# A change to a kernel

A Trainium2 kernel in raw Bass. Each change is traced through the code before it is run; then its result is given, and at the end why.

## The inputs

From the reference program:

~~~python
kernel_name = 'mk_macaron_d1_jaxref_r8_bf0d4b'
_drawn_inputs = setup_inputs
def setup_inputs(seed: int=0):
    np.random.seed(seed)
    _w = jnp.asarray
    def _L0_attn_setup():
        import jax, jax.numpy as jnp
        import numpy as np
        DIM = 128
        HEADS = 16
        HEAD_DIM = 64
        WINDOW = 64
        key = jax.random.key(seed)
        ks = jax.random.split(key, 9)
        s = lambda fan_in: 1.0 / np.sqrt(fan_in)
        x = jax.random.normal(ks[0], (2, 256, DIM), dtype=jnp.float32)
        W1 = jax.random.uniform(ks[1], (DIM, DIM), jnp.float32, -s(DIM), s(DIM))
        b1 = jax.random.uniform(ks[2], (DIM,), jnp.float32, -s(DIM), s(DIM))
        W2 = jax.random.uniform(ks[3], (DIM, DIM), jnp.float32, -s(DIM), s(DIM))
        b2 = jax.random.uniform(ks[4], (DIM,), jnp.float32, -s(DIM), s(DIM))
        Wg = jax.random.uniform(ks[5], (3 * HEADS * HEAD_DIM, DIM), jnp.float32, -s(DIM), s(DIM))
        bg = jax.random.uniform(ks[6], (3 * HEADS * HEAD_DIM,), jnp.float32, -s(DIM), s(DIM))
        Wo = jax.random.uniform(ks[7], (DIM, HEADS * HEAD_DIM), jnp.float32, -s(HEADS * HEAD_DIM), s(HEADS * HEAD_DIM))
        bo = jax.random.uniform(ks[8], (DIM,), jnp.float32, -s(HEADS * HEAD_DIM), s(HEADS * HEAD_DIM))
        return {'x': x, 'W1': W1, 'b1': b1, 'W2': W2, 'b2': b2, 'Wg': Wg, 'bg': bg, 'Wo': Wo, 'bo': bo}
    _L0_attn_in = _L0_attn_setup()
    def _L0_ffn_setup():
        import jax, jax.numpy as jnp
        import numpy as np
        DIM = 128
        HIDDEN = 384
        SCALE = 1.0 / 127.0
        def _dequant(w_int, dtype):
            return w_int.astype(dtype) * jnp.asarray(SCALE, dtype)
        key = jax.random.key(seed)
        k_x, k_g, k_u, k_d = jax.random.split(key, 4)
        x = jax.random.normal(k_x, (4, 256, DIM), dtype=jnp.float32)
        w_gate = jax.random.randint(k_g, (HIDDEN, DIM), -127, 128, dtype=jnp.int32)
        w_up = jax.random.randint(k_u, (HIDDEN, DIM), -127, 128, dtype=jnp.int32)
        w_down = jax.random.randint(k_d, (DIM, HIDDEN), -127, 128, dtype=jnp.int32)
        return {'x': x, 'w_gate': w_gate, 'w_up': w_up, 'w_down': w_down}
    _L0_ffn_in = _L0_ffn_setup()
    _d = {'L0_attn_x': _L0_attn_in['x'], 'L0_attn_W1': _L0_attn_in['W1'], 'L0_attn_b1': _L0_attn_in['b1'], 'L0_attn_W2': _L0_attn_in['W2'], 'L0_attn_b2': _L0_attn_in['b2'], 'L0_attn_Wg': _L0_attn_in['Wg'], 'L0_attn_bg': _L0_attn_in['bg'], 'L0_attn_Wo': _L0_attn_in['Wo'], 'L0_attn_bo': _L0_attn_in['bo'], 'L0_ffn_w_gate': _L0_ffn_in['w_gate'], 'L0_ffn_w_up': _L0_ffn_in['w_up'], 'L0_ffn_w_down': _L0_ffn_in['w_down']}
    _x0 = _d['L0_attn_x']
    _d['L0_attn_x'] = jax.random.normal(jax.random.fold_in(jax.random.key(seed), 1), (4, 1024, 128), dtype=_x0.dtype)
    del _x0
    return _d
def setup_inputs(seed=0):
    import zlib
    import numpy as np
    out = dict(_drawn_inputs(seed))
    spreads = {}
    factors = {'L0_attn_W1': 8.0,
     'L0_attn_b1': 8.0,
     'L0_attn_W2': 8.0,
     'L0_attn_b2': 8.0,
     'L0_attn_Wg': 8.0,
     'L0_attn_bg': 8.0,
     'L0_attn_Wo': 8.0,
     'L0_attn_bo': 8.0}
    for name, (base, spread) in spreads.items():
        noise = np.random.default_rng([zlib.crc32(name.encode()), seed]).standard_normal(out[name].shape)
        drawn = base * np.exp(spread * noise) if base else spread * noise
        out[name] = jnp.asarray(drawn.astype(out[name].dtype))
    for name, factor in factors.items():
        out[name] = (out[name] * factor).astype(out[name].dtype)
    return out
~~~

## The kernel

This version passes the check below. Parts that the changes do not touch are left out, as marked.

~~~python
from contextlib import ExitStack
import concourse.bass as bass
from concourse import mybir
F32 = mybir.dt.float32
F32R = mybir.dt.float32r
BF16 = mybir.dt.bfloat16
I32 = mybir.dt.int32
ALU = mybir.AluOpType
ACT = mybir.ActivationFunctionType
AX = mybir.AxisListType
P = 128
BANK = 512
MASKED = -3.0e38
EPS = 1e-5
class Tally:
    def __init__(self, sem, events, step=1):
        self.sem, self.events, self.step = sem, list(events), step
        self.per_pass = len(self.events) * step
    def after(self, event, turn):
        return (turn + 1) * self.per_pass + (self.events.index(event) + 1) * self.step
    def before(self, event, turn):
        return turn * self.per_pass + (self.events.index(event) + 1) * self.step
def macaron(nc, x, w1t, b1, w2t, b2, wqkvt, bqk, bv, wot, bo, wgatet, wupt, wdownt, out):
    TOK, D = x.shape
    BATCH, N = 4, TOK // 4
    DH, WINDOW = 64, 64
    PAIRS = wot.shape[0] // P
    TURNS = BATCH * PAIRS
    HID = wgatet.shape[1]
    HB = HID // P
    FS = 1.0 / 127.0
    CH = 512
    CHUNKS = TOK // CH
    CT = CH // P
    assert D == P and N == 1024 and CH == BANK
    STEPS = N // P
# ... lines 37 to 42 left out
    T_LAG, PV_LAG = 3, 5
    HEADS = "AB"
    SCORE = (0, 2)
    TRANSPOSED = (4, 5)
    ATTEND = 6
    MISC = 7
    ATTEND_AT = {5: 0, 7: 1, 1: 2, 3: 3}
    OUTPUTS = {6: "o0", 0: "o1", 2: "o2", 4: "o3"}
    JOBS = {1: "v0", 2: "k0", 3: "v1", 4: "k1", 5: "q0", 6: "q1"}
    FIRST = {"k0": 4, "k1": 5, "q0": 6, "q1": 3}
    JOB_ORDER = list(JOBS.values())
    T_BANK = {"ln1": 1, "ln2": 7}
    DOWN = 0
    WORK = 7
    hidden_keys = [(q * P + WINDOW, w) for q, w in zip(at_step, width)]
    EARLY = [lo >= BANK for lo, _ in hidden_keys]
    with ExitStack() as ctx:
        def sb(name, shape, dt=F32):
            return ctx.enter_context(nc.sbuf_tensor(name, shape, dt))
        def sem(name):
            return ctx.enter_context(nc.semaphore(name))
# ... lines 64 to 71 left out
        bo_row = sb("bo_row", [1, P])
        ones_row = sb("ones_row", [1, P])
        bo_all = sb("bo_all", [P, P])
        wo_sb = sb("wo_sb", [P, PAIRS, P])
# ... lines 76 to 78 left out
        h_sb = sb("h_sb", [P, TOK])
        probs = [sb(f"probs{c}", [P, 2, width[c]]) for c in range(STEPS)]
# ... lines 81 to 84 left out
        recips = sb("recips", [P, STEPS, 2])
        qt = [[sb(f"qt{r}{s}", [P, N], F32R) for s in range(2)] for r in range(2)]
        kt = [[sb(f"kt{r}{s}", [P, N], F32R) for s in range(2)] for r in range(2)]
        wq_sb = sb("wq_sb", [P, PAIRS * P])
        vs = [sb(f"vs{r}", [P, STEPS, P]) for r in range(2)]
        ends = {c: sb(f"ends{c}", [P, 2 * DH]) for c in range(STEPS) if shared[c]}
        vh = sb("vh", [P, STEPS - 1, P])
        attn = sb("attn", [P, STEPS // 2, 2 * P])
        hslot = [sb(f"hslot{r}", [P, N]) for r in range(2)]
        wslot = [sb(f"wslot{r}", [P, 3, P]) for r in range(2)]
        bslot = [sb(f"bslot{r}", [P, 2]) for r in range(2)]
        LNS = ["ln1", "ln2"]
        xn = {"ln1": [sb(f"xn_ln1{k}", [P, CT, D]) for k in range(2)], "ln2": [sb("xn_ln2", [P, CT, D])]}
# ... lines 98 to 100 left out
        veps = {ln: sb(f"veps_{ln}", [P, CT]) for ln in LNS}
        mhalf = sb("mhalf", [P, CT])
        xth = [sb(f"xth{k}", [P, 2, CH], F32R) for k in range(2)]
        gated = sb("gated", [P, HB, CH])
        hidden = [probst[k][:].rearrange("p t q -> p (t q)")[:, 0:HB * CH].rearrange("p (j n) -> p j n", j=HB) for k in range(2)]
        x2t = sb("x2t", [P, CH])
        y1 = sb("y1", [P, CH])
        iload = probs[1][:].rearrange("p h n -> p (h n)").bitcast(I32)
        bvx = vs[0]
        banks = ctx.enter_context(nc.psum_tensor("banks", [P, 8, BANK], F32))
        ints_loaded = sem("ints_loaded")
        x_loaded = [sem(f"x_loaded{k}") for k in range(3)]
        loaded = sem("loaded")
# ... lines 114 to 117 left out
        bq_scaled = sem("bq_scaled")
        bvx_ready = sem("bvx_ready")
        bo_done = sem("bo_done")
        stored = sem("stored")
        idle = sem("idle")
        table = sem("table")
        class Phase:
            pass
        def phase(name, lns):
            t = Phase()
            T = lambda n, ev, step=1: Tally(sem(f"{name}_{n}"), ev, step)
            t.stat = {ln: T(f"stat_{ln}", [f"{s}{k}" for s in "sa" for k in range(CT)]) for ln in lns}
            t.rstd = {ln: T(f"rstd_{ln}", ["e", "r"]) for ln in lns}
            t.norm = {ln: T(f"norm_{ln}", [f"n{k}" for k in range(CT)] if ln == "ln1" else ["n3"]) for ln in lns}
            t.tr = {ln: T(f"tr_{ln}", ["t"]) for ln in lns}
            t.copied = {ln: T(f"copied_{ln}", ["c"]) for ln in lns}
            t.xlo = T("xlo", ["l"])
            t.gu = T("gu", [f"g{j}" for j in range(HB)] + [f"u{j}" for j in range(HB)])
            t.silu = T("silu", [f"g{j}" for j in range(HB)])
            t.hid = T("hid", [f"h{j}" for j in range(HB)])
            t.down = T("down", ["d"])
            t.x1 = T("x1", ["x"])
            t.biased = T("biased", ["b"])
            t.m1 = T("m1", ["m"])
            t.y1 = T("y1", ["y"])
            t.m2 = T("m2", ["m"])
            t.h = T("h", ["h"])
            return t
        pa, pd = phase("a", LNS), phase("d", LNS[:1])
        T = lambda n, ev, step=1: Tally(sem(n), ev, step)
        by_head = [f"{c}{h}" for c in range(STEPS) for h in HEADS]
# ... lines 149 to 156 left out
        def taker(c, g):
            return int(g == 2) if c % 2 else g % 2
# ... lines 159 to 161 left out
        proj_qk = T("proj_qk", ["k0", "k1", "q0", "q1"])
# ... lines 163 to 166 left out
        wo_done = T("wo_done", ["o0", "o1", "o2", "o3"])
        wo_added = T("wo_added", ["o0", "o1", "o2", "o3"])
        halves = T("halves", HEADS, 16)
        slots = T("slots", ["h", "w", "q", "b"], 16)
        credits = {
            "sync": [slots, halves],
            "vector": [masked, maxed, inverted, taken[1], v_done, wo_added, qk_done],
            "scalar": [exped, taken[0], attn_out, qk_high],
            "tensor": [scored, turned, attended, proj_qk, proj_v, wo_done],
            "gpsimd": [normed],
        }
        for t in (pa, pd):
            credits["vector"] += [*t.stat.values(), t.xlo, t.hid, t.x1]
            credits["gpsimd"] += [*t.rstd.values(), t.norm["ln1"], t.biased]
            credits["tensor"] += [*t.tr.values(), t.gu, t.down, t.m1, t.m2]
            credits["scalar"] += [*t.copied.values(), t.silu, t.y1, t.h]
        credits["vector"] += [pa.norm["ln2"]]
        def done(eng, tally, event, t):
            if t >= 0:
                eng.wait_ge(tally.sem, tally.after(event, t))
        def chunk(t):
            return slice(t * CH, (t + 1) * CH)
        def give_credits(eng, name):
            for t in credits[name]:
                eng.sem_inc(t.sem, t.per_pass)
        def half(h):
            return slice(DH * h, DH * h + DH)
        def back(i, c, lag):
            return (i, c - lag) if c >= lag else (i - 1, c - lag + STEPS)
        def two_back(i, c):
            p = c // 2
            return (p - 2, i) if p >= 2 else (p + 2, i - 1)
        def last_pair(i, p):
            return (p - 1, i) if p else (STEPS // 2 - 1, i - 1)
        def job_turn(job, i):
            return i + 1 if job[0] in "kq" else i - 1 if job in ("o1", "o2", "o3") else i
        def runs(job, carry, more):
            return more if job[0] in "kq" else carry or job not in ("o1", "o2", "o3")
        block = ctx.enter_context(nc.Block())
        @block.sync
        def _(sp):
# ... lines 208 to 210 left out
            x_parts = [slice(0, CT), slice(CT, 2 * CT), slice(2 * CT, TOK // P)]
            sp.dma_start(resident[:, x_parts[0], :], x_src[:, x_parts[0], :]).then_inc(x_loaded[0], 16)
            for dst, src in ((iload[:, 0:HID], wgatet), (iload[:, HID:2 * HID], wupt),
                             (iload[:, 2 * HID:3 * HID].rearrange("p (j n) -> p j n", j=HB), wdownt.rearrange("(j p) n -> p j n", p=P))):
                sp.dma_start(dst, src).then_inc(ints_loaded, 16)
            for k in (1, 2):
                sp.dma_start(resident[:, x_parts[k], :], x_src[:, x_parts[k], :]).then_inc(x_loaded[k], 16)
            for dst, src in (
                (w1_sb[:], w1t), (w2_sb[:], w2t), (b1_sb[:], b1), (b2_sb[:], b2),
                (bqk_sb[:], bqk.rearrange("p (g t) -> p g t", t=2)), (bv_sb[:], bv),
                (wo_sb[:], wot.rearrange("(g p) n -> p g n", p=P)), (bo_row[:], bo), (wq_sb[:], wqkvt[:, 0:PAIRS * P]),
            ):
                sp.dma_start(dst, src).then_inc(loaded, 16)
            w_src = wqkvt.rearrange("p (t g n) -> p t g n", t=3, n=P)
            def load_slots(n, r):
                h_at = sp.snap((n // PAIRS) * N) if not isinstance(n, int) else 0
                g_at = sp.snap(n % PAIRS) if not isinstance(n, int) else n
                if not isinstance(n, int):
                    sp.wait_ge(proj_v.sem, proj_v.after("v1", n - 2))
                    sp.wait_ge(qk_done.sem, qk_done.after("q1", n - 2))
                if not (isinstance(n, int) and n == 0):
                    sp.wait_ge(slots.sem, slots.after("b", n - 1))
                sp.dma_start(hslot[r][:], h_sb[:, bass.ds(h_at, N)]).then_inc(slots.sem, 16)
                sp.dma_start(wslot[r][:, 1:3, :].unsqueeze(2), w_src[:, 1:3, bass.ds(g_at, 1), :]).then_inc(slots.sem, 16)
                sp.dma_start(wslot[r][:, 0:1, :], wq_sb[:].rearrange("p (g n) -> p g n", n=P)[:, bass.ds(g_at, 1), :]).then_inc(slots.sem, 16)
                sp.dma_start(bslot[r][:].unsqueeze(1), bqk_sb[:, bass.ds(g_at, 1), :]).then_inc(slots.sem, 16)
            sp.wait_ge(bq_scaled, 2)
            sp.wait_ge(pa.h.sem, pa.h.after("h", N // CH - 1))
            load_slots(0, 0)
            load_slots(1, 1)
            def value_halves(n, r):
                sp.wait_ge(v_done.sem, v_done.after("v1", n))
                sp.wait_ge(attended.sem, attended.after(STEPS // 2 - 1, n - 1))
                for h in range(2):
                    sp.dma_start(vh[half(h), :, half(h)], vs[r][0:DH, 1:STEPS, half(h)]).then_inc(halves.sem, 16)
            sp.wait_ge(zeroed, 1)
            sp.wait_ge(pa.h.sem, pa.h.after("h", CHUNKS - 1))
            with sp.Fori(0, TURNS // 2 - 1) as i:
                for r in range(2):
                    value_halves(i * 2 + r, r)
                    load_slots(i * 2 + 2 + r, r)
            for r in range(2):
                value_halves(TURNS - 2 + r, r)
            out_dst = out.rearrange("(k p) d -> p k d", p=P)
            with sp.Fori(0, CHUNKS) as t:
                at = sp.snap(t * CT)
                sp.wait_ge(pd.x1.sem, pd.x1.after("x", t))
                sp.dma_start(out_dst[:, bass.ds(at, CT), :], resident[:, bass.ds(at, CT), :]).then_inc(stored, 16)
            sp.wait_ge(stored, 16 * CHUNKS)
        @block.gpsimd
        def _(pool):
# ... lines 262 to 271 left out
            def rstd_of(ph, ln, t):
                done(pool, ph.stat[ln], f"a{CT - 1}", t)
                done(pool, ph.norm[ln], "n3", t - 3)
                pool.sem_inc(idle, 1)
                nc.gpsimd.tensor_scalar(veps[ln][:], mv[ln][t % 3][:, :, 1], EPS, None, ALU.add).then_inc(ph.rstd[ln].sem, 1)
                done(pool, ph.rstd[ln], "e", t)
                nc.gpsimd.tensor_tensor(rstd[ln][t % 3][:], veps[ln][:], mhalf[:], ALU.pow).then_inc(ph.rstd[ln].sem, 1)
            def layernorm(ph, t):
                done(pool, ph.rstd["ln1"], "r", t)
                done(pool, ph.tr["ln1"], "t", t - 2)
                pool.sem_inc(idle, 1)
                for k in range(CT):
                    nc.gpsimd.tensor_scalar(xn["ln1"][t % 2][:, k, :], xres[:, t * CH + k * D:t * CH + (k + 1) * D], mv["ln1"][t % 3][:, k, 0:1],
                                            rstd["ln1"][t % 3][:, k:k + 1], ALU.subtract, ALU.mult).then_inc(ph.norm["ln1"].sem, 1)
            def add_bias(t):
                if t == 0:
                    pool.wait_ge(bo_done, 2)
                done(pool, pa.norm["ln2"], "n3", t)
                here = xres[:, chunk(t)].rearrange("p (k d) -> p k d", d=D)
                nc.gpsimd.tensor_tensor(here, here, bo_all[:].unsqueeze(1).to_broadcast([P, CT, P]), ALU.add).then_inc(pa.biased.sem, 1)
            def feed_forward(ph):
                for t in range(3):
                    rstd_of(ph, "ln1", t)
                    if t < 2:
                        layernorm(ph, t)
                if ph is pa:
                    nc.gpsimd.memset(vh[:], 0.0).then_inc(zeroed, 1)
                for t in range(CHUNKS + 2):
                    if ph is pa and 0 <= t - 2 < CHUNKS:
                        rstd_of(pa, "ln2", t - 2)
                    if t + 2 < CHUNKS:
                        layernorm(ph, t + 2)
                    if ph is pa and 0 <= t - 2 < CHUNKS:
                        add_bias(t - 2)
                    if t + 3 < CHUNKS:
                        rstd_of(ph, "ln1", t + 3)
            feed_forward(pa)
            def normalise(c, i):
                pool.wait_ge(inverted.sem, inverted.after(c, i))
                pool.sem_inc(idle, 1)
                for h in range(2):
                    here = probs[c][:, h, 0:fulls[c] * P]
                    last = nc.gpsimd.tensor_scalar(here, here, recips[:, c, h:h + 1], None, ALU.mult)
                    if shared[c]:
                        last = nc.gpsimd.tensor_scalar(ends[c][:, half(h)], probs[c][:, h, fulls[c] * P:width[c]], recips[:, c, h:h + 1], None, ALU.mult)
                    last.then_inc(normed.sem, 1)
# ... lines 318 to 322 left out
        def _(act):
            give_credits(act, "scalar")
            def queries_keys(name, n, r, bank=MISC):
                kind, j = name[0], int(name[1])
                act.wait_ge(proj_qk.sem, proj_qk.after(name, n))
                nc.scalar.activation((qt if kind == "q" else kt)[r][0][:, j * BANK:(j + 1) * BANK], banks[:, bank, :], ACT.Identity,
                                     bias=bslot[r][:, 0:1] if kind == "q" else bslot[r][:, 1:2]).then_inc(qk_high.sem, 1)
            def copy_transposed(ph, ln, t):
                done(act, ph.tr[ln], "t", t)
                if ln == "ln1":
                    done(act, ph.gu, f"u{HB - 1}", t - 2)
                    nc.scalar.activation(xth[t % 2][:, 0, :], banks[:, T_BANK[ln], :], ACT.Copy).then_inc(ph.copied[ln].sem, 1)
                else:
                    done(act, ph.m1, "m", t - 1)
                    nc.scalar.activation(x2t[:], banks[:, T_BANK[ln], :], ACT.Copy).then_inc(ph.copied[ln].sem, 1)
            def silus(ph, t):
                for j in range(HB):
                    done(act, ph.gu, f"g{j}", t)
                    done(act, ph.hid, f"h{j}", t - 1)
                    nc.scalar.activation(gated[:, j, :], banks[:, 1 + j, :], ACT.Silu, scale=FS).then_inc(ph.silu.sem, 1)
            def inner(t):
                done(act, pa.m1, "m", t)
                done(act, pa.m2, "m", t - 1)
                nc.scalar.activation(y1[:], banks[:, T_BANK["ln2"], :], ACT.Silu, bias=b1_sb[:]).then_inc(pa.y1.sem, 1)
            def hidden_state(t):
                done(act, pa.m2, "m", t)
                nc.scalar.activation(h_sb[:, chunk(t)], banks[:, T_BANK["ln2"], :], ACT.Identity, bias=b2_sb[:]).then_inc(pa.h.sem, 1)
            def feed_forward(ph):
                if ph is pa:
                    copy_transposed(ph, "ln1", 0)
                for t in range(CHUNKS + 3):
                    if t < CHUNKS:
                        silus(ph, t)
                    if ph is pa and t == 0:
                        act.wait_ge(bo_done, 1)
                        nc.scalar.activation(bo_all[:], banks[:, WORK, 0:P], ACT.Copy).then_inc(bo_done, 1)
                    if ph is pa and 0 <= t - 3 < CHUNKS:
                        hidden_state(t - 3)
                    if t + 1 < CHUNKS:
                        copy_transposed(ph, "ln1", t + 1)
                    if ph is pa and 0 <= t - 2 < CHUNKS:
                        if t - 2 == CHUNKS - 1:
                            queries_keys("q0", 0, 0, FIRST["q0"])
                        copy_transposed(pa, "ln2", t - 2)
                        if t - 2 == CHUNKS - 2:
                            queries_keys("k0", 0, 0, FIRST["k0"])
                        if t - 2 == CHUNKS - 1:
                            queries_keys("q1", 0, 0, FIRST["q1"])
                        inner(t - 2)
                        if t - 2 == CHUNKS - 2:
                            queries_keys("k1", 0, 0, FIRST["k1"])
                        if t - 2 == CHUNKS - 1:
                            act.wait_ge(pa.y1.sem, pa.y1.after("y", t - 2))
                            nc.scalar.activation(spare[:], b1_sb[:], ACT.Exp, scale=0.0).then_inc(table, 1)
            feed_forward(pa)
            def exps(c, i):
                act.wait_ge(turned.sem, turned.after((c, groups[c] - 1), i - 1))
                for h in range(2):
                    act.wait_ge(maxed.sem, maxed.after(f"{c}{HEADS[h]}", i))
                    src = banks[:, SCORE[h]:SCORE[h] + 2, :].rearrange("p b n -> p (b n)")[:, 0:width[c]]
                    nc.scalar.activation(probs[c][:, h, :], src, ACT.Exp, bias=negmax[:, c, h:h + 1],
                                         accum_out=sums[:, c, h:h + 1]).then_inc(exped.sem, 1)
            def take(c, g, i):
                act.wait_ge(turned.sem, turned.after((c, g), i))
                act.wait_ge(attended.sem, attended.after(*two_back(i, c)))
                w = min(4, turns_in[c] - 4 * g)
                nc.scalar.activation(probst[c // 2 % 2][:, 4 * g:4 * g + w, c % 2 * P:(c % 2 + 1) * P],
                                     banks[:, TRANSPOSED[g % 2], 0:w * P].rearrange("p (t q) -> p t q", q=P), ACT.Copy).then_inc(taken[0].sem, 1)
            def attention_out(p, i):
                act.wait_ge(attended.sem, attended.after(p, i))
                act.wait_ge(wo_done.sem, wo_done.after(f"o{p}", i - 1))
                nc.scalar.activation(attn[:, p, :], banks[:, ATTEND, 0:2 * P], ACT.Copy).then_inc(attn_out.sem, 1)
            def step(c, i, r, carry=True, more=True):
                ti, tc = back(i, c, T_LAG)
                turning = carry or c >= T_LAG
                mine = [g for g in range(groups[tc]) if turning and taker(tc, g) == 0]
                for g in mine:
                    if g < 2:
                        take(tc, g, ti)
                exps(c, i)
                if c in ATTEND_AT and (carry or c >= PV_LAG):
                    for g in mine:
                        if g >= 2:
                            take(tc, g, ti)
                    attention_out(ATTEND_AT[c], i if c >= PV_LAG else i - 1)
                job = JOBS.get(c, "none")
                if job[0] in "kq" and runs(job, carry, more):
                    queries_keys(job, job_turn(job, i), 1 - r if job_turn(job, 0) else r)
                if c not in ATTEND_AT or not (carry or c >= PV_LAG):
                    for g in mine:
                        if g >= 2:
                            take(tc, g, ti)
            for c in range(STEPS):
                step(c, 0, 0, carry=False)
            with act.Fori(0, TURNS // 2 - 1) as i2:
                for c in range(STEPS):
                    step(c, i2 * 2 + 1, 1)
# ... lines 420 to 434 left out
        def _(dve):
# ... lines 436 to 439 left out
            def statistics(ph, ln, t):
                done(dve, ph.norm[ln], "n3", t - 3)
                if ln == "ln2":
                    done(dve, ph.x1, "x", t)
                for k in range(CT):
                    nc.vector.bn_stats(stats[ln][t % 2][:, k, :], xres[:, t * CH + k * D:t * CH + (k + 1) * D]).then_inc(ph.stat[ln].sem, 1)
                done(dve, ph.stat[ln], f"s{CT - 1}", t)
                for k in range(CT):
                    nc.vector.bn_aggr(mv[ln][t % 3][:, k, :], stats[ln][t % 2][:, k, :]).then_inc(ph.stat[ln].sem, 1)
            def layernorm2(t):
                done(dve, pa.tr["ln2"], "t", t - 1)
                done(dve, pa.rstd["ln2"], "r", t)
                for k in range(CT):
                    last = nc.vector.tensor_scalar(xn["ln2"][0][:, k, :], xres[:, t * CH + k * D:t * CH + (k + 1) * D], mv["ln2"][t % 3][:, k, 0:1],
                                                   rstd["ln2"][t % 3][:, k:k + 1], ALU.subtract, ALU.mult)
                last.then_inc(pa.norm["ln2"].sem, 1)
            def low(ph, t):
                done(dve, ph.copied["ln1"], "c", t)
                done(dve, ph.gu, f"u{HB - 1}", t - 2)
                nc.vector.tensor_tensor(xth[t % 2][:, 1, :], banks[:, T_BANK["ln1"], :], xth[t % 2][:, 0, :], ALU.subtract).then_inc(ph.xlo.sem, 1)
            def gate(ph, t):
                for j in range(HB):
                    done(dve, ph.silu, f"g{j}", t)
                    done(dve, ph.gu, f"u{j}", t)
                    done(dve, ph.down, "d", t - 2)
                    nc.vector.tensor_tensor(hidden[t % 2][:, j, :], gated[:, j, :], banks[:, 1 + HB + j, :], ALU.mult).then_inc(ph.hid.sem, 1)
            def residual(ph, t):
                done(dve, ph.down, "d", t)
                here = xres[:, chunk(t)]
                nc.vector.scalar_tensor_tensor(out=here, in0=banks[:, DOWN, :], scalar=0.5 * FS * FS, in1=here,
                                               op0=ALU.mult, op1=ALU.add).then_inc(ph.x1.sem, 1)
            def queries_keys_low(name, n, r, bank=MISC):
                kind, j = name[0], int(name[1])
                dve.wait_ge(qk_high.sem, qk_high.after(name, n))
                high, low = (t[:, j * BANK:(j + 1) * BANK] for t in (qt if kind == "q" else kt)[r])
                nc.vector.scalar_tensor_tensor(out=low, in0=banks[:, bank, :], scalar=bslot[r][:, 0:1] if kind == "q" else bslot[r][:, 1:2],
                                               in1=high, op0=ALU.add, op1=ALU.subtract).then_inc(qk_done.sem, 1)
            def feed_forward(ph):
                if ph is pa:
                    for t in range(3):
                        dve.wait_ge(x_loaded[t], 16)
                        statistics(ph, "ln1", t)
                        if t == 0:
                            dve.wait_ge(ints_loaded, 16 * 3)
                            nc.vector.tensor_copy(wff[:], iload[:, 0:2 * HID].rearrange("p (j n) -> p j n", n=P)).then_inc(weights_ready, 1)
                            nc.vector.tensor_copy(wdn[:], iload[:, 2 * HID:3 * HID].rearrange("p (j n) -> p j n", n=P)).then_inc(weights_ready, 1)
                if ph is pa:
                    low(ph, 0)
                    dve.wait_ge(loaded, 16 * 9)
                    for g in range(PAIRS):
                        nc.vector.tensor_scalar(bvx[:, g, :], bvx[:, g, :], bv_sb[:, g:g + 1], None, ALU.mult).then_inc(bvx_ready, 1)
                    nc.vector.tensor_scalar(bqk_sb[:, :, 0], bqk_sb[:, :, 0], DH ** -0.5, None, ALU.mult).then_inc(bq_scaled, 1)
                    nc.vector.tensor_scalar(wq_sb[:], wq_sb[:], DH ** -0.5, None, ALU.mult).then_inc(bq_scaled, 1)
                for t in range(CHUNKS + 2):
                    if t < CHUNKS:
                        gate(ph, t)
                    if ph is pa and 0 <= t - 2 < CHUNKS:
                        layernorm2(t - 2)
                    if t + 1 < CHUNKS:
                        low(ph, t + 1)
                    if t + 3 < CHUNKS:
                        statistics(ph, "ln1", t + 3)
                    if 0 <= t - 1 < CHUNKS:
                        residual(ph, t - 1)
                        if ph is pa:
                            statistics(pa, "ln2", t - 1)
                        if ph is pa and t == CHUNKS:
                            queries_keys_low("k0", 0, 0, FIRST["k0"])
                            queries_keys_low("k1", 0, 0, FIRST["k1"])
            feed_forward(pa)
            def row_max(c, i):
# ... lines 511 to 513 left out
                for heads in ([slice(0, 2)] if lo < BANK < hi else [slice(0, 1), slice(1, 2)]):
                    here = rows[:, heads, lo:hi]
                    hidden = mask[:, 0:hi - lo].unsqueeze(1).to_broadcast([P, here.shape[1], hi - lo])
                    last = nc.vector.tensor_tensor(here, here, hidden, ALU.add)
                last.then_inc(masked.sem, 1)
                dve.wait_ge(masked.sem, masked.after(c, i))
                for h in range(2):
                    dve.wait_ge(scored.sem, scored.after(f"{c}{HEADS[h]}", i))
                    nc.vector.tensor_reduce(negmax[:, c, h:h + 1], rows[:, h, 0:hi], AX.X, ALU.max, negate=True).then_inc(maxed.sem, 1)
            def invert(c, i):
                dve.wait_ge(exped.sem, exped.after(f"{c}B", i))
                nc.vector.reciprocal(recips[:, c, :], sums[:, c, :]).then_inc(inverted.sem, 1)
            def take(c, g, i):
                dve.wait_ge(turned.sem, turned.after((c, g), i))
                dve.wait_ge(attended.sem, attended.after(*two_back(i, c)))
                w = min(4, turns_in[c] - 4 * g)
                nc.vector.tensor_copy(probst[c // 2 % 2][:, 4 * g:4 * g + w, c % 2 * P:(c % 2 + 1) * P],
                                      banks[:, TRANSPOSED[g % 2], 0:w * P].rearrange("p (t q) -> p t q", q=P)).then_inc(taken[1].sem, 1)
            def values(name, n, r):
                j = int(name[1])
                dve.wait_ge(proj_v.sem, proj_v.after(name, n))
                nc.vector.tensor_copy(vs[r][:, 4 * j:4 * j + 4, :].rearrange("p m d -> p (m d)"), banks[:, MISC, :]).then_inc(v_done.sem, 1)
# ... lines 536 to 544 left out
            def evict(job, i, r, carry, more):
# ... lines 546 to 553 left out
                else:
                    queries_keys_low(job, job_turn(job, i), 1 - r if job_turn(job, 0) else r)
            def step(c, i, r, carry=True, more=True):
                ti, tc = back(i, c, T_LAG)
                turning = carry or c >= T_LAG
                row_max(c, i)
                for g in range(groups[tc]):
                    if turning and taker(tc, g) == 1:
                        take(tc, g, ti)
                job = JOBS.get(c, "none")
                if job[0] == "v":
                    evict(job, i, r, carry, more)
                invert(c, i)
                if c in OUTPUTS:
                    evict(OUTPUTS[c], i, r, carry, more)
                if job[0] in "kq":
                    evict(job, i, r, carry, more)
            queries_keys_low("q0", 0, 0, FIRST["q0"])
            queries_keys_low("q1", 0, 0, FIRST["q1"])
            for c in range(STEPS):
                step(c, 0, 0, carry=False)
            with dve.Fori(0, TURNS // 2 - 1) as i2:
                for c in range(STEPS):
                    step(c, i2 * 2 + 1, 1)
# ... lines 578 to 595 left out
        def _(pe):
# ... lines 597 to 610 left out
            def gate_up(ph, t):
                done(pe, ph.xlo, "l", t)
                for j in range(2 * HB):
                    if j < HB:
                        done(pe, ph.silu, f"g{j}", t - 1)
                    else:
                        done(pe, ph.hid, f"h{j - HB}", t - 1)
                    if ph is pd and t == 0 and 1 + j == ATTEND:
                        pe.wait_ge(wo_added.sem, wo_added.after("o3", TURNS - 1))
                    mm(banks[:, 1 + j, :], wff[:, j, :], xth[t % 2][:, 0, :], start=True, stop=False)
                    mm(banks[:, 1 + j, :], wff[:, j, :], xth[t % 2][:, 1, :], start=False, stop=True).then_inc(ph.gu.sem, 1)
            def down(ph, t):
                done(pe, ph.hid, f"h{HB - 1}", t)
                done(pe, ph.x1, "x", t - 1)
                for k in range(CT):
# ... lines 626 to 628 left out
                    if k == 1 and ph is pa and 0 <= t - 1 < CHUNKS:
                        transposed(pa, "ln2", t - 1)
                last.then_inc(ph.down.sem, 1)
            def inner(t):
                done(pe, pa.copied["ln2"], "c", t)
                mm(banks[:, T_BANK["ln2"], :], w1_sb[:], x2t[:], start=True, stop=True).then_inc(pa.m1.sem, 1)
            def outer(t):
                done(pe, pa.y1, "y", t)
                mm(banks[:, T_BANK["ln2"], :], w2_sb[:], y1[:], start=True, stop=True).then_inc(pa.m2.sem, 1)
            def project(name, n, r, bank=MISC):
                kind, j = name[0], int(name[1])
                if name == "k0":
                    pe.wait_ge(slots.sem, slots.after("b", n))
                w = wslot[r][:, "qkv".index(kind), :]
                bank = banks[:, bank, :]
                if kind != "v":
                    last = mm(bank, w, hslot[r][:, j * BANK:(j + 1) * BANK], start=True, stop=True)
                else:
                    for m in range(4):
                        toks = slice((4 * j + m) * P, (4 * j + m + 1) * P)
                        last = mm(bank[:, m * P:(m + 1) * P], hslot[r][:, toks], w, start=True, stop=True)
                last.then_inc((proj_v if kind == "v" else proj_qk).sem, 1)
            def feed_forward(ph):
                if ph is pa:
                    transposed(ph, "ln1", 0)
                    pe.wait_ge(weights_ready, 2)
                for t in range(CHUNKS + 3):
                    if t < CHUNKS:
                        gate_up(ph, t)
                    if ph is pa and t == 0:
                        pe.wait_ge(loaded, 16 * 9)
                        pe.wait_ge(consts, 2)
                        pe.wait_ge(bvx_ready, PAIRS)
                        for g in range(PAIRS):
                            mm(banks[:, WORK, 0:P], bvx[:, g, :], wo_sb[:, g, :], start=(g == 0), stop=False)
                        mm(banks[:, WORK, 0:P], ones_row[:], bo_row[:], start=False, stop=True).then_inc(bo_done, 1)
                    if ph is pa and t == 2:
                        pe.wait_ge(bo_done, 2)
                    if ph is pa and 0 <= t - 3 < CHUNKS:
                        outer(t - 3)
                    if t + 1 < CHUNKS:
                        transposed(ph, "ln1", t + 1)
                    if 0 <= t - 1 < CHUNKS:
                        down(ph, t - 1)
                        if ph is pa and t == CHUNKS:
                            project("k0", 0, 0, FIRST["k0"])
                    elif ph is pa and 0 <= t - 2 < CHUNKS:
                        project("q0", 0, 0, FIRST["q0"])
                        transposed(pa, "ln2", t - 2)
                        project("q1", 0, 0, FIRST["q1"])
                    if ph is pa and 0 <= t - 2 < CHUNKS:
                        inner(t - 2)
                    if ph is pa and t == CHUNKS:
                        project("k1", 0, 0, FIRST["k1"])
            pe.wait_ge(gp_const, 5)
            feed_forward(pa)
            def misc_read(job, n):
                if job[0] in "kq":
                    pe.wait_ge(qk_done.sem, qk_done.after(job, n))
                else:
                    pe.wait_ge(v_done.sem, v_done.after(job, n))
# ... lines 690 to 755 left out
            def turns_of(c, i, gs):
                for g in gs:
                    if g < groups[c]:
                        turn(c, g, i)
            def step(c, i, r, carry=True, more=True):
                ti, tc = back(i, c, T_LAG)
                turning = carry or c >= T_LAG
                attending = c in ATTEND_AT and (carry or c >= PV_LAG)
                score(c, i, r)
                if turning:
                    turns_of(tc, ti, (0, 1))
                job = JOBS.get(c, "none")
                if c in JOBS and runs(job, carry, more):
                    k = JOB_ORDER.index(job)
                    earlier = [name for name in JOB_ORDER[:k] if runs(name, carry, more)]
                    name, t = (earlier[-1], i) if earlier else (JOB_ORDER[-1], i - 1)
                    misc_read(name, job_turn(name, t))
                    if not carry and k == 0:
                        done(pe, pa.h, "h", CHUNKS - 1)
                    project(job, job_turn(job, i), 1 - r if job_turn(job, 0) else r)
                if turning and attending:
                    turns_of(tc, ti, (2, 3))
                if attending:
                    attend(ATTEND_AT[c], *((i, r) if c >= PV_LAG else (i - 1, 1 - r)))
                if c in OUTPUTS and runs(OUTPUTS[c], carry, more):
                    output(OUTPUTS[c], job_turn(OUTPUTS[c], i))
                if turning and not attending:
                    turns_of(tc, ti, (2, 3))
# ... lines 784 to 804 left out
def kernel(L0_attn_x, L0_attn_W1, L0_attn_b1, L0_attn_W2, L0_attn_b2, L0_attn_Wg, L0_attn_bg, L0_attn_Wo, L0_attn_bo,
# ... lines 806 to 822 left out
    for name, a in arrays.items():
        feed[f"in_{name}"] = np.ascontiguousarray(a)
        args.append(nc.dram_tensor(f"in_{name}", a.shape, mybir.dt.from_np(a.dtype), kind="ExternalInput").ap())
    out = nc.dram_tensor("y", arrays["x"].shape, F32, kind="ExternalOutput").ap()
# ... lines 827 to 830 left out
~~~

## The check

Each version is built for the chip and then run in the instruction-level simulator with its race detector on. The run must end, and the outputs must be finite and agree with the reference within bounds. A version can fail by a data race, a semaphore race, a deadlock, NaN or inf, wrong values, a read of memory that it has not written, or a refusal by the build. The simulator fills memory that was never written with NaN and refuses most reads of bytes that still belong to an earlier tile.

## Change 1, to the kernel above

~~~diff
--- before.py
+++ after.py
@@ -85,13 +85,14 @@
         recips = sb("recips", [P, STEPS, 2])
         qt = [[sb(f"qt{r}{s}", [P, N], F32R) for s in range(2)] for r in range(2)]
         kt = [[sb(f"kt{r}{s}", [P, N], F32R) for s in range(2)] for r in range(2)]
-        wq_sb = sb("wq_sb", [P, PAIRS * P])
+        wq_sb = probs[3][:].rearrange("p h n -> p (h n)")[:, 0:PAIRS * P]
+        wsplit = sb("wsplit", [P, 2, 2, P], F32R)
         vs = [sb(f"vs{r}", [P, STEPS, P]) for r in range(2)]
         ends = {c: sb(f"ends{c}", [P, 2 * DH]) for c in range(STEPS) if shared[c]}
         vh = sb("vh", [P, STEPS - 1, P])
         attn = sb("attn", [P, STEPS // 2, 2 * P])
         hslot = [sb(f"hslot{r}", [P, N]) for r in range(2)]
-        wslot = [sb(f"wslot{r}", [P, 3, P]) for r in range(2)]
+        wslot = [sb("wslot0", [P, 3, P]), sb("wslot1", [P, 1, P])]
         bslot = [sb(f"bslot{r}", [P, 2]) for r in range(2)]
         LNS = ["ln1", "ln2"]
         xn = {"ln1": [sb(f"xn_ln1{k}", [P, CT, D]) for k in range(2)], "ln2": [sb("xn_ln2", [P, CT, D])]}
@@ -101,6 +102,12 @@
         veps = {ln: sb(f"veps_{ln}", [P, CT]) for ln in LNS}
         mhalf = sb("mhalf", [P, CT])
         xth = [sb(f"xth{k}", [P, 2, CH], F32R) for k in range(2)]
+        hsplit = [xth[k][:].rearrange("p a n -> p (a n)") for k in range(2)]
+        wk_raw = vs[1][:].rearrange("p k d -> p (k d)")
+        w_parts = (kt[1], kt[0])
+        h_parts = qt[1]
+        h_dram = nc.dram_tensor("h_split", [P, 2, TOK], F32, kind="Internal").ap()
+        w_dram = nc.dram_tensor("w_split", [P, 2, 2, PAIRS * P], F32, kind="Internal").ap()
         gated = sb("gated", [P, HB, CH])
         hidden = [probst[k][:].rearrange("p t q -> p (t q)")[:, 0:HB * CH].rearrange("p (j n) -> p j n", j=HB) for k in range(2)]
         x2t = sb("x2t", [P, CH])
@@ -121,6 +128,11 @@
         stored = sem("stored")
         idle = sem("idle")
         table = sem("table")
+        w_high = sem("w_high")
+        w_low = sem("w_low")
+        w_stored = sem("w_stored")
+        h_stored = sem("h_stored")
+        first_slot = sem("first_slot")
         class Phase:
             pass
         def phase(name, lns):
@@ -142,6 +154,8 @@
             t.y1 = T("y1", ["y"])
             t.m2 = T("m2", ["m"])
             t.h = T("h", ["h"])
+            t.h_high = T("h_high", ["h"])
+            t.h_low = T("h_low", ["h"])
             return t
         pa, pd = phase("a", LNS), phase("d", LNS[:1])
         T = lambda n, ev, step=1: Tally(sem(n), ev, step)
@@ -167,19 +181,20 @@
         wo_done = T("wo_done", ["o0", "o1", "o2", "o3"])
         wo_added = T("wo_added", ["o0", "o1", "o2", "o3"])
         halves = T("halves", HEADS, 16)
-        slots = T("slots", ["h", "w", "q", "b"], 16)
+        slots = T("slots", ["h", "w", "b"], 16)
+        parts = T("parts", ["h0", "h1", "w"], 16)
         credits = {
-            "sync": [slots, halves],
+            "sync": [slots, parts, halves],
             "vector": [masked, maxed, inverted, taken[1], v_done, wo_added, qk_done],
             "scalar": [exped, taken[0], attn_out, qk_high],
             "tensor": [scored, turned, attended, proj_qk, proj_v, wo_done],
             "gpsimd": [normed],
         }
         for t in (pa, pd):
-            credits["vector"] += [*t.stat.values(), t.xlo, t.hid, t.x1]
+            credits["vector"] += [*t.stat.values(), t.xlo, t.hid, t.x1, t.h_low]
             credits["gpsimd"] += [*t.rstd.values(), t.norm["ln1"], t.biased]
             credits["tensor"] += [*t.tr.values(), t.gu, t.down, t.m1, t.m2]
-            credits["scalar"] += [*t.copied.values(), t.silu, t.y1, t.h]
+            credits["scalar"] += [*t.copied.values(), t.silu, t.y1, t.h, t.h_high]
         credits["vector"] += [pa.norm["ln2"]]
         def done(eng, tally, event, t):
             if t >= 0:
@@ -218,7 +233,7 @@
             for dst, src in (
                 (w1_sb[:], w1t), (w2_sb[:], w2t), (b1_sb[:], b1), (b2_sb[:], b2),
                 (bqk_sb[:], bqk.rearrange("p (g t) -> p g t", t=2)), (bv_sb[:], bv),
-                (wo_sb[:], wot.rearrange("(g p) n -> p g n", p=P)), (bo_row[:], bo), (wq_sb[:], wqkvt[:, 0:PAIRS * P]),
+                (wo_sb[:], wot.rearrange("(g p) n -> p g n", p=P)), (bo_row[:], bo), (wq_sb, wqkvt[:, 0:PAIRS * P]), (wk_raw, wqkvt[:, PAIRS * P:2 * PAIRS * P]),
             ):
                 sp.dma_start(dst, src).then_inc(loaded, 16)
             w_src = wqkvt.rearrange("p (t g n) -> p t g n", t=3, n=P)
@@ -231,13 +246,42 @@
                 if not (isinstance(n, int) and n == 0):
                     sp.wait_ge(slots.sem, slots.after("b", n - 1))
                 sp.dma_start(hslot[r][:], h_sb[:, bass.ds(h_at, N)]).then_inc(slots.sem, 16)
-                sp.dma_start(wslot[r][:, 1:3, :].unsqueeze(2), w_src[:, 1:3, bass.ds(g_at, 1), :]).then_inc(slots.sem, 16)
-                sp.dma_start(wslot[r][:, 0:1, :], wq_sb[:].rearrange("p (g n) -> p g n", n=P)[:, bass.ds(g_at, 1), :]).then_inc(slots.sem, 16)
+                sp.dma_start(wslot[r][:, 2 - 2 * r, :].unsqueeze(1), w_src[:, 2, bass.ds(g_at, 1), :]).then_inc(slots.sem, 16)
                 sp.dma_start(bslot[r][:].unsqueeze(1), bqk_sb[:, bass.ds(g_at, 1), :]).then_inc(slots.sem, 16)
+            def store_rows(t):
+                sp.wait_ge(pa.h_low.sem, pa.h_low.after("h", t))
+                for k in range(2):
+                    sp.dma_start(h_dram[:, k, chunk(t)], h_parts[k][:, t % 2 * CH:(t % 2 + 1) * CH].bitcast(F32)).then_inc(h_stored, 16)
+            def load_parts(n):
+                h_at = sp.snap((n // PAIRS) * N) if not isinstance(n, int) else 0
+                g_at = sp.snap((n % PAIRS) * P) if not isinstance(n, int) else n * P
+                if not isinstance(n, int):
+                    sp.wait_ge(proj_qk.sem, proj_qk.after("q1", n - 1))
+                    sp.wait_ge(parts.sem, parts.after("w", n - 1))
+                for k in range(2):
+                    sp.dma_start(hsplit[k].bitcast(F32), h_dram[:, k, bass.ds(h_at, N)]).then_inc(parts.sem, 16)
+                sp.dma_start(wsplit[:].bitcast(F32), w_dram[:, :, :, bass.ds(g_at, P)]).then_inc(parts.sem, 16)
             sp.wait_ge(bq_scaled, 2)
+            for j, src in enumerate((wq_sb, wk_raw)):
+                sp.dma_start(wslot[0][:, j, :], src[:, 0:P]).then_inc(first_slot, 16)
+            for j in range(2):
+                sp.wait_ge(w_low, j + 1)
+                for k in range(2):
+                    sp.dma_start(w_dram[:, j, k, :], w_parts[j][k][:].bitcast(F32)).then_inc(w_stored, 16)
+            store_rows(0)
+            store_rows(1)
             sp.wait_ge(pa.h.sem, pa.h.after("h", N // CH - 1))
             load_slots(0, 0)
             load_slots(1, 1)
+            for t in range(2, CHUNKS - 2):
+                store_rows(t)
+            sp.wait_ge(pa.gu.sem, pa.gu.after(f"u{HB - 1}", CHUNKS - 1))
+            sp.wait_ge(w_stored, 16 * 4)
+            sp.wait_ge(h_stored, 16 * 2 * (CHUNKS - 2))
+            load_parts(1)
+            for t in range(CHUNKS - 2, CHUNKS):
+                store_rows(t)
+            sp.wait_ge(h_stored, 16 * 2 * CHUNKS)
             def value_halves(n, r):
                 sp.wait_ge(v_done.sem, v_done.after("v1", n))
                 sp.wait_ge(attended.sem, attended.after(STEPS // 2 - 1, n - 1))
@@ -249,6 +293,7 @@
                 for r in range(2):
                     value_halves(i * 2 + r, r)
                     load_slots(i * 2 + 2 + r, r)
+                    load_parts(i * 2 + 2 + r)
             for r in range(2):
                 value_halves(TURNS - 2 + r, r)
             out_dst = out.rearrange("(k p) d -> p k d", p=P)
@@ -347,6 +392,15 @@
             def hidden_state(t):
                 done(act, pa.m2, "m", t)
                 nc.scalar.activation(h_sb[:, chunk(t)], banks[:, T_BANK["ln2"], :], ACT.Identity, bias=b2_sb[:]).then_inc(pa.h.sem, 1)
+                act.wait_ge(pa.h.sem, pa.h.after("h", t))
+                if t >= 2:
+                    act.wait_ge(h_stored, 16 * 2 * (t - 1))
+                nc.scalar.activation(h_parts[0][:, t % 2 * CH:(t % 2 + 1) * CH], h_sb[:, chunk(t)], ACT.Copy).then_inc(pa.h_high.sem, 1)
+            def weight_parts():
+                act.wait_ge(bq_scaled, 2)
+                act.wait_ge(loaded, 16 * 10)
+                for j, src in enumerate((wq_sb, wk_raw)):
+                    nc.scalar.activation(w_parts[j][0][:], src, ACT.Copy).then_inc(w_high, 1)
             def feed_forward(ph):
                 if ph is pa:
                     copy_transposed(ph, "ln1", 0)
@@ -356,6 +410,8 @@
                     if ph is pa and t == 0:
                         act.wait_ge(bo_done, 1)
                         nc.scalar.activation(bo_all[:], banks[:, WORK, 0:P], ACT.Copy).then_inc(bo_done, 1)
+                    if ph is pa and t == 1:
+                        weight_parts()
                     if ph is pa and 0 <= t - 3 < CHUNKS:
                         hidden_state(t - 3)
                     if t + 1 < CHUNKS:
@@ -365,6 +421,7 @@
                             queries_keys("q0", 0, 0, FIRST["q0"])
                         copy_transposed(pa, "ln2", t - 2)
                         if t - 2 == CHUNKS - 2:
+                            act.wait_ge(w_stored, 16 * 4)
                             queries_keys("k0", 0, 0, FIRST["k0"])
                         if t - 2 == CHUNKS - 1:
                             queries_keys("q1", 0, 0, FIRST["q1"])
@@ -413,6 +470,8 @@
                         if g >= 2:
                             take(tc, g, ti)
             for c in range(STEPS):
+                if c == 1:
+                    act.wait_ge(h_stored, 16 * 2 * CHUNKS)
                 step(c, 0, 0, carry=False)
             with act.Fori(0, TURNS // 2 - 1) as i2:
                 for c in range(STEPS):
@@ -468,6 +527,16 @@
                 here = xres[:, chunk(t)]
                 nc.vector.scalar_tensor_tensor(out=here, in0=banks[:, DOWN, :], scalar=0.5 * FS * FS, in1=here,
                                                op0=ALU.mult, op1=ALU.add).then_inc(ph.x1.sem, 1)
+            def weight_rests():
+                for j, src in enumerate((wq_sb, wk_raw)):
+                    dve.wait_ge(w_high, j + 1)
+                    nc.vector.tensor_tensor(w_parts[j][1][:], src, w_parts[j][0][:], ALU.subtract).then_inc(w_low, 1)
+            def row_rests(t):
+                done(dve, pa.h_high, "h", t)
+                if t >= 2:
+                    dve.wait_ge(h_stored, 16 * 2 * (t - 1))
+                cols = slice(t % 2 * CH, (t % 2 + 1) * CH)
+                nc.vector.tensor_tensor(h_parts[1][:, cols], h_sb[:, chunk(t)], h_parts[0][:, cols], ALU.subtract).then_inc(pa.h_low.sem, 1)
             def queries_keys_low(name, n, r, bank=MISC):
                 kind, j = name[0], int(name[1])
                 dve.wait_ge(qk_high.sem, qk_high.after(name, n))
@@ -485,11 +554,11 @@
                             nc.vector.tensor_copy(wdn[:], iload[:, 2 * HID:3 * HID].rearrange("p (j n) -> p j n", n=P)).then_inc(weights_ready, 1)
                 if ph is pa:
                     low(ph, 0)
-                    dve.wait_ge(loaded, 16 * 9)
+                    dve.wait_ge(loaded, 16 * 10)
                     for g in range(PAIRS):
                         nc.vector.tensor_scalar(bvx[:, g, :], bvx[:, g, :], bv_sb[:, g:g + 1], None, ALU.mult).then_inc(bvx_ready, 1)
                     nc.vector.tensor_scalar(bqk_sb[:, :, 0], bqk_sb[:, :, 0], DH ** -0.5, None, ALU.mult).then_inc(bq_scaled, 1)
-                    nc.vector.tensor_scalar(wq_sb[:], wq_sb[:], DH ** -0.5, None, ALU.mult).then_inc(bq_scaled, 1)
+                    nc.vector.tensor_scalar(wq_sb, wq_sb, DH ** -0.5, None, ALU.mult).then_inc(bq_scaled, 1)
                 for t in range(CHUNKS + 2):
                     if t < CHUNKS:
                         gate(ph, t)
@@ -503,6 +572,10 @@
                         residual(ph, t - 1)
                         if ph is pa:
                             statistics(pa, "ln2", t - 1)
+                        if ph is pa and t == 2:
+                            weight_rests()
+                        if ph is pa and 3 <= t <= CHUNKS:
+                            row_rests(t - 3)
                         if ph is pa and t == CHUNKS:
                             queries_keys_low("k0", 0, 0, FIRST["k0"])
                             queries_keys_low("k1", 0, 0, FIRST["k1"])
@@ -571,6 +644,9 @@
             queries_keys_low("q0", 0, 0, FIRST["q0"])
             queries_keys_low("q1", 0, 0, FIRST["q1"])
             for c in range(STEPS):
+                if c == 1:
+                    for t in range(CHUNKS - 2, CHUNKS):
+                        row_rests(t)
                 step(c, 0, 0, carry=False)
             with dve.Fori(0, TURNS // 2 - 1) as i2:
                 for c in range(STEPS):
@@ -637,16 +713,25 @@
                 mm(banks[:, T_BANK["ln2"], :], w2_sb[:], y1[:], start=True, stop=True).then_inc(pa.m2.sem, 1)
             def project(name, n, r, bank=MISC):
                 kind, j = name[0], int(name[1])
+                whole = isinstance(n, int) and n == 0
                 if name == "k0":
+                    if whole:
+                        pe.wait_ge(slots.sem, slots.after("b", n))
+                        pe.wait_ge(first_slot, 16 * 2)
+                    else:
+                        pe.wait_ge(parts.sem, parts.after("w", n))
+                if name == "v0":
                     pe.wait_ge(slots.sem, slots.after("b", n))
-                w = wslot[r][:, "qkv".index(kind), :]
                 bank = banks[:, bank, :]
-                if kind != "v":
-                    last = mm(bank, w, hslot[r][:, j * BANK:(j + 1) * BANK], start=True, stop=True)
-                else:
+                if kind == "v":
                     for m in range(4):
                         toks = slice((4 * j + m) * P, (4 * j + m + 1) * P)
-                        last = mm(bank[:, m * P:(m + 1) * P], hslot[r][:, toks], w, start=True, stop=True)
+                        last = mm(bank[:, m * P:(m + 1) * P], hslot[r][:, toks], wslot[r][:, 2 - 2 * r, :], start=True, stop=True)
+                elif whole:
+                    last = mm(bank, wslot[0][:, "qk".index(kind), :], hslot[r][:, j * BANK:(j + 1) * BANK], start=True, stop=True)
+                else:
+                    for t, (sw, sh) in enumerate(((0, 0), (0, 1), (1, 0))):
+                        last = mm(bank, wsplit[:, "qk".index(kind), sw, :], hsplit[sh][:, j * BANK:(j + 1) * BANK], start=t == 0, stop=t == 2)
                 last.then_inc((proj_v if kind == "v" else proj_qk).sem, 1)
             def feed_forward(ph):
                 if ph is pa:
@@ -656,7 +741,7 @@
                     if t < CHUNKS:
                         gate_up(ph, t)
                     if ph is pa and t == 0:
-                        pe.wait_ge(loaded, 16 * 9)
+                        pe.wait_ge(loaded, 16 * 10)
                         pe.wait_ge(consts, 2)
                         pe.wait_ge(bvx_ready, PAIRS)
                         for g in range(PAIRS):
~~~

### Trace

1. The hunks in order:
- `wq_sb` becomes a view of `probs[3]`; `wsplit` is added; `wslot[1]` shrinks to one slice.
- `hsplit` views `xth`; `wk_raw` views `vs[1]`; `w_parts` are `kt[1]`, `kt[0]`; `h_parts` is `qt[1]`; DRAM gets `h_split` and `w_split`.
- Semaphores `w_high`, `w_low`, `w_stored`, `h_stored`, `first_slot`, and tallies `h_high`, `h_low` are added.
- `slots` drops "q"; `parts` (three events, step 16) is added; credits are extended.
- SP: tenth load, changed `load_slots`, new `store_rows` and `load_parts`.
- ACT: high parts of rows and weights, waits on `w_stored` and `h_stored`.
- DVE: `weight_rests`, `row_rests`, last two row chunks at `c == 1`.
- PE: `project` waits on `parts` for n other than 0 and runs three products; `loaded` threshold is 160.

2. Constants. TOK is 4096 and CH is 512, so CHUNKS = 8. `wot.shape[0]` is HEADS * HEAD_DIM = 1024, so PAIRS = 8 and TURNS = 32. `wq_sb` needs 1024 columns of `probs[3]`, so `width[3]` must be at least 512. The width table is left out; this is not decided here.

3. Do the weight views outlive their readers? ACT reads `wq_sb` and `wk_raw` after `loaded` 160 and `bq_scaled` 2. DVE waits `w_high` j + 1, and SP waits `w_low` j + 1 before storing. ACT waits `w_stored` 64 (four DMAs of 16, all of them) before `queries_keys("k0", 0, 0, ...)` writes `kt[0]`. `first_slot` 32 is both DMAs and PE waits for it at k0. Scores follow that PE wait, and `exps(3, 0)` follows the scores through `maxed`. The `vs[1]` write at turn 1 is later still. The aliases are covered.

4. Is the `xth` view free when `load_parts(1)` writes it? SP waits `pa.gu.after(f"u{HB - 1}", CHUNKS - 1)`, the last pass-a matmul reading `xth`. All ACT and DVE writes of it precede that matmul. That access is ordered.

5. Row stores, by hand. ACT's `hidden_state(2)` overwrites half 0 of `qt[1][0]` after `act.wait_ge(h_stored, 16 * 2 * (t - 1))`, which is 32. Chunk 0 contributes two DMAs, 32 in all. But `store_rows(1)` waits only for `h_low` of chunk 1, not for `h_stored`, so four DMAs can be in flight on one semaphore. The Trainium skill's page on DMA bandwidth and descriptors warns that two DMAs in flight on one semaphore can fill each other's count. The same page says each engine's increment lands after its earlier writes, but engines run independently. A value of 32 can therefore contain chunk 1 increments while an engine of chunk 0 is behind. This is a possible semaphore race; whether it is met depends on how DMA completions interleave.

6. Do the h stores deadlock? `row_rests(0)` to `row_rests(5)` run at DVE t = 3 to 8. `hidden_state(7)` needs 192, which six stored chunks give. SP stores chunks 2 to 5 before `load_parts(1)`. Chunks 6 and 7 need `row_rests` at DVE `c == 1`, reached after `invert(0, 0)`, which needs only ACT step 0. ACT waits for 256 at its own `c == 1`, after that step. No cycle here.

7. Now the `parts` arithmetic. `Tally.per_pass` is 3 * 16 = 48. `after("w", n)` returns (n + 1) * 48 + 3 * 16. For n = 1 this is 96 + 48 = 144. For comparison, `slots.after("b", 0)` is 48 + 48 = 96: one credit of 48 plus the three DMAs of `load_slots(0, 0)`.

8. What reaches `parts.sem` before that wait? `give_credits` adds `t.per_pass` for each tally of its list, which is 48 for `parts`. The call for "sync" lies in lines left out, but the `slots` total of step 7 is consistent with one such credit. SP never calls `load_parts(0)`: the first call is `load_parts(1)`, whose three DMAs add 48. The total is 96. Turn 0, for which the formula reserves 48, contributes nothing.

9. Who waits for 144? PE in turn 0, `c = 2`: `JOBS[2]` is "k0", and `job_turn("k0", 0)` is 1. `runs` returns `more`, whose default is True. `project("k0", 1, 1)` has `whole` false, so `pe.wait_ge(parts.sem, parts.after("w", n))` demands 144 against 96.

10. Can a later `load_parts` supply the missing 48? The next is `load_parts(i * 2 + 2 + r)` with n = 2, inside the Fori. Before it, `value_halves(0, 0)` waits `v_done.after("v1", 0)`. "v1" is job 3 in turn 0, projected by PE in `c = 3`, after the blocked k0 on the same in-order queue. Even past that, `load_parts(2)` itself waits `parts.after("w", 1)`, again 144. No printed line increments `parts` otherwise. SP and PE hold each other for ever.

11. Would another reading of the credits rescue it? `halves` and `slots` each have a turn 0, so one credit per tally suits them; `parts` starts one turn later under the same rule. The omitted SP lines are not touched by the diff, so they cannot name `parts` specially.

12. The bias slot. PE's k0 for n = 1 and later no longer waits `slots.after("b", n)`; only v0 does, which comes a turn later. ACT reads `bslot[r]` after `proj_qk`, so from n = 2 on only the later `parts` DMA stands between the bias load and its reader. Both span 128 partitions, hence 16 engines each, and the strongly ordered increments would put the bias bytes first on silicon; no semaphore states it. The first such use lies behind the blocked wait.

13. Operands. The three products read F32R on both sides, start on the first and stop on the third, in one 512-column bank. DRAM and SBUF shapes match: `wsplit` [P, 2, 2, 128] against `w_dram[:, :, :, ds]`. The value slice is index 2 for r = 0 and index 0 for r = 1, on both the load and the use.

14. Weighing. The `h_stored` partial wait is an earlier but only possible fault. The missing turn 0 increments on `parts` stop the run on every schedule: 144 is wanted, 96 is the most that can arrive. The forecast is a hang at the second pair's first key projection, with a semaphore race report on `h_stored` as the alternative.

Verdict before the run: it deadlocks (chance of passing: 3 in 100).

### Result

The version failed with a semaphore race.

~~~text
SemaphoreRace: Activation (I-759) waits for semaphore $118 h_stored >= 32, which can be met by SP (I-81) (incremented it to 16), SP (I-82) (incremented it to 32) and also by SP (I-84) (incremented it to 48), SP (I-85) (incremented it to 64): on hardware the wait may pass after either.
~~~

## Trying a fix

Step 5 found it: Activation's `h_stored` >= 32 can take increments of SP (I-84) and (I-85), chunk 1's stores, for chunk 0's. `store_rows` must wait for the earlier chunks, which also orders DVE's waits. Steps 7 to 10 (`parts` turns) need repair too, and the patch also states the bias wait of step 12.

~~~diff
--- before.py
+++ after.py
@@ -251,4 +251,6 @@
             def store_rows(t):
                 sp.wait_ge(pa.h_low.sem, pa.h_low.after("h", t))
+                if t > 0:
+                    sp.wait_ge(h_stored, 16 * 2 * t)
                 for k in range(2):
                     sp.dma_start(h_dram[:, k, chunk(t)], h_parts[k][:, t % 2 * CH:(t % 2 + 1) * CH].bitcast(F32)).then_inc(h_stored, 16)
@@ -258,5 +260,5 @@
                 if not isinstance(n, int):
                     sp.wait_ge(proj_qk.sem, proj_qk.after("q1", n - 1))
-                    sp.wait_ge(parts.sem, parts.after("w", n - 1))
+                    sp.wait_ge(parts.sem, parts.after("w", n - 2))
                 for k in range(2):
                     sp.dma_start(hsplit[k].bitcast(F32), h_dram[:, k, bass.ds(h_at, N)]).then_inc(parts.sem, 16)
@@ -716,11 +718,9 @@
                 whole = isinstance(n, int) and n == 0
                 if name == "k0":
+                    pe.wait_ge(slots.sem, slots.after("b", n))
                     if whole:
-                        pe.wait_ge(slots.sem, slots.after("b", n))
                         pe.wait_ge(first_slot, 16 * 2)
                     else:
-                        pe.wait_ge(parts.sem, parts.after("w", n))
-                if name == "v0":
-                    pe.wait_ge(slots.sem, slots.after("b", n))
+                        pe.wait_ge(parts.sem, parts.after("w", n - 1))
                 bank = banks[:, bank, :]
                 if kind == "v":
~~~

Each chunk's stores now start after all earlier stores have counted, so no later increment can stand in for one of them. `parts` asks for 96 at pair 1, which the likely credit of 48 and three loads supply, and `load_parts(2)` waits for the same 96. The `k0` wait on `slots` covers `bslot`. No new cycle appears, since SP's added wait needs only its own DMAs. The remaining risk is a data race on an alias or a wrong assumption about the left-out credits. Chance of passing: 80 in 100.

The patched version passed the check.

The pass confirms that the `h_stored` waits are no longer reported and that the run ends with `parts` wanting 96; the patched version was not run on a chip. The patch cures the reported race, and by the code it also removes the fault of `parts`, which no run had reached. It gives up the overlap of one chunk's row stores with the next chunk's. The moved `slots` wait orders the bias load before k0, but no run tested that hunk alone. The credit of 48 rests on left-out lines.

## Why change 1 failed

A wait for part of a semaphore's total must not be reachable by increments of a DMA that is neither ordered after the wait nor after the increments it counts. The message shows this rule, and the Trainium skill's page on DMA bandwidth and descriptors gives the ground: each of 16 engines posts its own increment. Eight engines through all four DMAs of chunks 0 and 1 already give 32.

Before the change there was no such store, and nothing reused `qt[1]` as a buffer for rows. `load_slots` shows the safe pattern: it waits for `slots.after("b", n - 1)` before it issues more DMAs on `slots`.

The second rule is that, unless a further credit stands in for the missing turns, a tally's formula must count from the first turn that really increments it. `parts` starts with pair 1, so its turn is n - 1.

On a chip the old wait could let ACT overwrite half 0 of `qt[1][0]` before chunk 0 is stored; that harm is possible by the page, and not run.

The trace in hindsight. Step 14 went wrong. Step 5 had the exact pair of chunks and the number 32, but said that whether the race is met "depends on how DMA completions interleave", and step 14 then called it an "only possible fault" and ranked it below the hang. The assumption left unchecked was that the race detector needs an unlucky schedule. The message reports a wait that "can be met by" other increments, so the printed threshold and the missing wait between `store_rows(0)` and `store_rows(1)` were enough. `hidden_state(2)` also runs in the first feed-forward, well before PE reaches `project("k0", 1, 1)`, so the race is met first.

The second fault, of steps 7 to 11, follows from the printed code if the left-out credit on `parts` is 48, but no run reached it. The patched version removes it: `parts.after("w", n - 1)` gives 96 for n = 1, and `load_parts(2)` waits for `parts.after("w", 0)`, also 96. The bias order of step 12 is stated in the patched version by k0's wait on `slots`; whether the check would have failed without it is not shown.

To carry over. Where DMAs share one semaphore, check for each partial threshold whether a later DMA is ordered neither after the wait nor after the increments that the wait counts. If so, expect this checker to report the wait without an unlucky schedule, and rank it by where the wait stands in the program.
